# A change to a kernel

A Trainium2 kernel in raw Bass. Each change is traced through the code before it is run; then its result is given, and at the end why.

## The inputs

From the reference program:

~~~python
kernel_name = 'mk_xattn_ffn_d1_seqx_r8_c8a8ea'
~~~

The reference program's inputs, by name, type and shape:

~~~text
x: float32 [4, 256, 256]
ctx_1024: float32 [4, 256, 128]
fside_BxSx2_0: float32 [4, 256, 2]
L0_xattn_Wq: float32 [256, 256]
L0_xattn_Wkv: float32 [128, 512]
L0_xattn_Wout: float32 [256, 256]
L0_xattn_bout: float32 [256]
L0_ffn_gate_w: float32 [256, 8]
L0_ffn_up_w: float32 [256, 1024]
L0_ffn_down_w: float32 [1024, 256]
L0_ffn_expert_weight: float32 [256, 256]
L0_ffn_ln_gamma: float32 [256]
L0_ffn_ln_beta: float32 [256]
~~~

## The kernel

This version passes the check below. Parts that the changes do not touch are left out, as marked.

~~~python
import numpy as np
import concourse.bass as bass
from concourse import mybir
from contextlib import ExitStack
PE_ORDER = """
id.3@0 id.3@0 id.3@0 id.3@0 id.3@0 id.3@0 cT.0@0 id.3@1 id.3@1 id.3@1 id.3@1 id.3@1 xT.0.0@1 TR.0@2 K.0@3 id.3@4
id.3@4 id.3@4 id.3@4 xT.0.1@4 Q.0.0@5 V.0@6 Q.0.1@7 TR.1@0 id.3@1 id.3@1 cT.1@1 id.3@2 TR.2@2 xT.1.0@3 B.0.1@45
B.0.4@23 B.0.3@76 B.0.2@01 B.0.6@45 B.0.5@26 V.1@1 MT.0@0 Q.1.0@4 TR.3@6 xT.2.0@1 MT.1@0 K.1@7 id.3@3 cT.2@3 id.3@2
B.1.7@2140 B.2.8@5637 Q.2.0@4 MT.2@2 K.2@1 MT.3@7 id.3@3 xT.3.0@3 B.3.9@0645 B.4.10@2731 PV.0@4 B.5.11@6052
B.6.12@3741 id.3@2 id.3@2 id.3@2 B.7.13@2057 B.8.14@1634 MT.4@7 Q.3.0@2 MT.5@7 PV.1@3 PV.2@1 B.9.15@6027 PV.3@4
B.10.16@3526 MT.6@1 o.0@7 id.3@0 id.3@0 B.11.17@0463 B.12.18@5217 id.3@6 MT.7@6 aT.0@0 PV.4@4 B.14.20@7530 W.0@6
MT.8@1 B.13.19@2405 PV.5@3 B.15.21@7614 B.16.22@0235 MT.9@1 PV.6@7 B.17.23@3014 PV.7@2 B.18.24@5640 B.19.25@3721
x2T.0@0 o.1@5 MT.10@6 PV.8@2 B.20.26@7460 MT.11@1 E.0@3 aT.1@5 B.21.27@0721 PV.9@6 B.22.28@4532 MT.12@7 W.1@1 id.3@6
B.23.29@6247 B.24.30@3015 MT.13@4 PV.10@2 B.25.31@5067 PV.11@3 B.26.32@1426 id.3@5 V.2@5 MT.14@3 x2T.1@7
B.28.34@0241 PV.12@6 B.27.33@3712 up0.0@0 MT.15@6 B.29.35@5231 PV.13@4 B.30.36@7603 MT.16@5 cT.3@1 E.1@4 o.2@0
B.31.37@7635 up1.0@2 MT.17@1 B.32.38@3760 PV.14@4 B.34.40@5120 B.33.39@7634 MT.18@2 PV.15@1 B.35.41@7324
B.36.42@6501 K.3@4 aT.2@7 o.3@3 V.3@2 MT.19@5 B.37.43@0674 up2.0@1 MT.20@5 up3.0@4 W.2@2 B.39.45@3517 B.38.44@6402
PV.16@7 PV.17@4 PV.18@2 B.40.46@6053 B.41.47@7214 aT.3@5 dna.0@6 MT.21@0 PV.19@3 B.42.48@4752 W.3@0 dnb.0 o.4@5
dna.1@7 MT.22@3 B.44.50@1042 PV.20@6 B.43.49@5341 MT.23@2 dnb.1 aT.4@6 MT.24@1 B.46.52@5342 B.45.51@0761 W.4@2
x2T.2@6 PV.21@7 B.47.53@3425 B.48.54@0167 MT.25@5 E.2@4 x2T.3@0 B.49.55@7521 PV.22@3 B.50.56@6027 MT.26@5 E.3@1
x2T.4@4 B.51.57@3026 PV.23@5 PV.24@2 B.52.58@0374 B.53.59@5612 MT.27@7 up0.1@3 MT.28@6 B.54.60@1745 PV.25@0
B.55.61@2634 up2.1@5 MT.29@4 B.56.62@6732 PV.26@1 B.57.63@4536 up1.1@2 MT.30@1 up3.1@3 o.5@4 PV.27@0 B.58.64@6257
B.60.0@34 B.59.0@01 dna.2@7 MT.31@2 aT.5@5 dnb.2 W.5@1 B.64.0@25 B.61.0@06 B.63.0@47 B.62.0@31 dna.3@5 x2T.5@2 E.4@4
o.6@7 PV.29@3 PV.30@1 PV.28@6 PV.31@0 aT.6@7 dnb.3 E.5@3 W.6@1 o.7@2 up1.2@7 aT.7@0 up3.2@6 up0.2@1 W.7@2 up2.2@0
dna.4@7 dna.5@4 x2T.6@6 dnb.4 x2T.7@1 E.6@2 up0.3@5 up2.3@0 up1.3@6 dnb.5 E.7@7 up3.3@1 dna.7@5 dna.6@3 dnb.6 dnb.7
"""
DVE_ORDER = """
bn1.0.0 bn1.0.1 ang nm1.0.0 nm1.0.1 bn1.1.0 dK.k.0 pad.k.0 dQ.q.0.0 pad.q.0.0 lo.k.0 bn1.2.0 bn1.3.0 dQ.q.0.1 rd.0.2
rd.0.3 rd.1.0 rd.1.3 rd.0.1 rd.0.0 rd.2.0 rd.2.3 rd.1.2 rd.1.1 rd.2.2 dQ.q.1.0 rd.2.1 dK.k.1 rd.3.2 rd.3.1 rd.3.0
rd.3.3 dQ.q.2.0 dK.k.2 rd.4.2 rd.4.3 rd.4.0 rd.4.1 rd.5.3 rd.5.2 rd.5.1 rd.5.0 rd.6.3 pad.q.2.0 rd.6.0 pad.k.2
dQ.q.3.0 rd.6.1 rd.6.2 rd.7.2 rd.7.3 rd.7.1 rd.7.0 do.0 rd.8.2 rd.8.1 rd.8.3 rd.8.0 rd.9.1 rd.9.0 dW.0 bn2.0 rd.9.2
rd.9.3 rd.10.2 rd.10.0 rd.10.3 rd.10.1 rd.11.3 nm2.0 rd.11.2 rd.11.1 rd.12.2 rd.11.0 rd.12.3 do.1 rd.12.1 rd.12.0
dE.0 rd.13.2 rd.13.3 rd.13.1 rd.13.0 dW.1 rd.14.2 rd.14.1 rd.14.3 rd.14.0 rd.15.2 bn2.1 rd.15.3 rd.15.0 nm2.1
rd.15.1 rd.16.1 rd.16.3 rd.16.2 rd.16.0 rd.17.2 rd.17.3 rd.17.0 rd.17.1 dE.1 rd.18.2 do.2 rd.18.3 rd.18.1 rd.18.0
rd.19.0 rd.19.2 rd.19.3 rd.19.1 rd.20.3 rd.20.2 rd.20.0 dK.k.3 rd.20.1 rd.21.3 do.3 pad.k.3 sq1.0 rd.21.2 dW.2
rd.22.3 rd.21.1 bn2.2 rd.21.0 nm2.2 rd.22.2 rd.22.0 rd.22.1 rd.23.3 sq3.0 rd.23.0 rd.23.2 dW.3 rd.23.1 bn2.3 dy.0
do.4 nm2.3 rd.24.0 rd.24.1 rd.24.3 rd.24.2 dy.1 rd.25.1 rd.25.2 rd.25.0 dW.4 rd.25.3 bn2.4 rd.26.3 rd.26.1 rd.26.2
rd.26.0 rd.27.2 dE.2 rd.27.3 nm2.4 rd.27.0 dE.3 rd.28.2 rd.27.1 rd.28.3 bn3.0 rd.28.0 rd.29.2 rd.28.1 rd.29.3 bn3.1
rd.29.0 rd.29.1 yg.1 rd.30.3 rd.30.2 yg.0 rd.30.0 rd.30.1 rd.31.2 rd.31.3 do.5 sq3.1 rd.31.1 rd.31.0 fin.0 dy.2
bn3.2 dW.5 bn2.5 nm2.5 fin.1 do.6 dW.6 dE.5 dE.4 do.7 bn2.6 nm2.6 dW.7 dy.3 bn3.3 yg.2 fin.2 sq3.2 bn2.7 sq2.2 nm2.7
dy.4 yg.3 dE.6 fin.3 dy.5 sq0.3 dE.7 bn3.4 sq3.3 sq2.3 bn3.5 yg.5 yg.4 fin.5 fin.4 dy.6 bn3.6 yg.6 dy.7 bn3.7 fin.6
yg.7 fin.7
"""
ACT_ORDER = """
ldx.0.0 ldpos probe ldwq ldx.3.0 stackk.0 acT.0 sin.0 wpermk axT.0.0 aTR.0 wpermq sin.1 axT.0.1 sc.k.0.6 hi.k.0
sc.q.0.0.7 sc.k.0.1 aTR.2 axT.1.0 aV.0 aTR.1 acT.1 hi.q.0.1 sc.q.0.1.3 ldc.2 sc.k.0.0 exptab aV.1 aMT.0 sc.q.0.1.4
axT.2.0 aMT.1 sc.q.0.1.0 aTR.3 acT.2 ex.0.0 ex.0.1 ldvec.0 hi.q.1.0 hi.k.1 ex.0.3 ex.0.2 aMT.2 aMT.3 axT.3.0 ex.1.1
ex.1.0 ex.1.2 ex.1.3 aPV.0 sc.q.1.0.4 ex.2.1 ex.2.3 ex.2.0 ex.2.2 ex.3.0 sc.k.1.5 aMT.4 ex.3.2 ex.3.3 ex.3.1
sc.k.1.4 hi.q.2.0 aMT.5 aPV.1 lddown.2 ldexpert.0 ex.4.0 aPV.2 ex.4.1 aPV.3 ex.4.2 ex.4.3 aMT.6 ex.5.0 ex.5.1 ex.5.2
aaT.0 aMT.7 hi.k.2 ex.5.3 aPV.4 ex.6.3 ex.6.2 sc.q.2.0.3 aMT.8 ex.6.1 ex.6.0 aPV.5 ex.7.0 ex.7.2 aMT.9 ex.7.3 ex.7.1
ex.8.1 ex.8.0 aPV.6 aPV.7 ex.8.2 ex.8.3 ex.9.1 aMT.10 ax2.0 ex.9.0 ex.9.2 aPV.8 aMT.11 ex.9.3 aaT.1 aE.0 ex.10.1
ldvec.1 sc.k.2.3 aPV.9 ex.10.2 aMT.12 ex.10.0 ex.10.3 ex.11.1 ex.11.3 ex.11.0 ex.11.2 aMT.13 aPV.10 hi.q.3.0 ex.12.0
aPV.11 ex.12.1 ex.12.3 ex.12.2 aMT.14 ax2.1 ex.13.3 ex.13.2 aPV.12 aV.2 ex.13.0 sc.q.3.0.4 ex.13.1 aMT.15 aup0.0
ex.14.0 aPV.13 ex.14.2 ex.14.3 aMT.16 ex.14.1 acT.3 ex.15.0 ex.15.1 aE.1 aMT.17 aup1.0 ex.15.3 ex.15.2 aPV.14
ex.16.3 ex.16.0 aMT.18 ex.16.1 ex.16.2 aPV.15 ex.17.0 ex.17.1 ex.17.3 ex.17.2 aaT.2 aMT.19 sc.q.3.0.1 aV.3 aMT.20
aup2.0 hi.k.3 ex.18.1 aup3.0 ex.18.0 ex.18.3 ex.18.2 sc.k.3.2 ex.19.1 ex.19.0 aPV.16 aPV.18 aPV.17 ex.19.2 ex.19.3
sc.k.3.5 ex.20.0 aaT.3 ex.20.1 aMT.21 ex.20.3 aPV.19 sc.q.3.0.0 ex.20.2 aMT.22 ex.21.2 aPV.20 ex.21.0 ex.21.1 aMT.23
ex.21.3 aaT.4 aMT.24 ex.22.1 ex.22.3 ex.22.2 ex.22.0 ax2.2 aPV.21 ex.23.1 ex.23.2 aMT.25 ex.23.3 ex.23.0 ax2.3
ex.24.0 ex.24.1 aE.2 aPV.22 ex.24.3 ex.24.2 aMT.26 ex.25.1 ex.25.0 ax2.4 aPV.23 aE.3 aPV.24 ex.25.3 ex.26.1 aMT.27
ex.26.0 ex.25.2 aMT.28 aup0.1 ex.27.1 ex.26.3 ex.27.0 ex.26.2 aMT.29 aup2.1 ex.27.2 aPV.26 ex.28.0 aPV.25 aup1.1
# ... lines 61 to 64 left out
POOL_ORDER = """
ident stackq.0 stackk.1 rs1.0.0 rs1.0.1 rs1.1.0 vconst.1 vconst.0 nm1.1.0 rs1.2.0 rs1.3.0 pad.q.0.1 lo.q.0.1 nm1.2.0
stackq.1 nm1.3.0 pad.q.1.0 pad.k.1 lo.k.1 lo.q.1.0 xb.0 stackq.3 mh.4 stackq.2 xb.2 mh.5 mh.6 mh.7 xb.3 mh.8 lo.k.2
rs2.0 mh.9 lo.q.2.0 mh.10 pad.q.3.0 mh.11 mh.12 mh.13 mh.14 rs2.1 mh.15 lo.q.3.0 xb.1 x2b.0 mh.16 mh.17 mh.18 sq0.0
mh.19 mh.20 lo.k.3 rs2.2 sq2.0 mh.21 rs2.3 mh.22 x2b.3 x2b.1 mh.23 mh.24 mh.25 mh.26 rs2.4 mh.27 mh.28 x2b.2 mh.29
sq0.1 mh.30 rs3.0 sq1.1 rs3.1 sq2.1 mh.31 rs2.5 x2b.4 rs3.2 rs2.6 x2b.5 sq1.2 sq0.2 rs3.3 rs2.7 x2b.6 sq1.3 rs3.4
rs3.5 x2b.7 rs3.6 rs3.7
"""
SP_ORDER = """
# ... lines 74 to 80 left out
def items(text):
    return [tuple(int(w) if w.isdigit() else w for w in item.partition("@")[0].split(".")) for item in text.split()]
def banks_of(text):
    return [[int(d) for d in item.partition("@")[2]] for item in text.split()]
def xattn_ffn_kernel(nc, x, ctx_in, pos, Wq, Wkv, Wout, bout, gate_w, up_w, down_w, expert_w,
                     gamma, beta, out):
    f32, f32r = mybir.dt.float32, mybir.dt.float32r
    ALU, ACT, AX = mybir.AluOpType, mybir.ActivationFunctionType, mybir.AxisListType
    P = 128
    B, N, D = x.shape
    CD = ctx_in.shape[2]
    HD = 8
    T = N // P
    U = B * T
    KC = D // P
    F = up_w.shape[1]
    FT = F // P
    E = gate_w.shape[1]
    HG = 4
    NM = 4
    G = 2 * NM
    Q = P // HG
    EPS = 1e-5
    SCALE = float(1.0 / np.sqrt(np.float32(HD)))
    FREQ1 = float(np.float32(10000.0) ** np.float32(-0.5))
    NBANK = 8
    MROW = 14
    PLAIN = 4
    MAGIC = 1.5 * 2.0 ** 23
    NPROBS, NNEG = 4, 3
    NUP = 4
    pe_order, dve_order, act_order, pool_order, sp_order = (
        items(text) for text in (PE_ORDER, DVE_ORDER, ACT_ORDER, POOL_ORDER, SP_ORDER))
    def burst_units(e):
        units = []
        if e[1]:
            k = e[1] - 1
            units += [("ST", k // 2, 2 * (k % 2) + r) for r in range(2)]
        if e[2]:
            k = e[2] - 1
            units += [("S", k // 2, 2 * ((k + 1) % 2) + r) for r in range(2)]
        return units
    def units_of(e):
        if e[0] == "B":
            return burst_units(e)
        return [] if e[0] == "dnb" else [("dn",) + e[1:]] if e[0] == "dna" else [e]
    BANK, TURN, FILLER, used = {}, {}, [], [0] * NBANK
    for e, banks in zip(pe_order, banks_of(PE_ORDER)):
        if e[0] == "id":
            FILLER.append((banks[0], used[banks[0]]))
            continue
        for unit, bank_no in zip(units_of(e), banks, strict=True):
            BANK[unit], TURN[unit] = bank_no, used[bank_no]
            used[bank_no] += 1
    S_NO = {u[1:]: k for k, u in enumerate(u for u in BANK if u[0] == "S")}
    ST_NO = {u[1:]: k for k, u in enumerate(u for u in BANK if u[0] == "ST")}
    LAST_RD = {e[1]: ("S",) + e[1:] for e in dve_order if e[0] == "rd"}
    LAST_EX = {e[1]: ("ST",) + e[1:] for e in act_order if e[0] == "ex"}
    FULL = {}
    for e in pe_order:
        if e[0] not in ("B", "dna", "id"):
            FULL[("dn",) + e[1:] if e[0] == "dnb" else e] = len(FULL) + 1
    tokens_of = lambda b: [(0, P), (P, N)] if b == 0 else [(0, N)]
    JOBS = {"k": [("k", b) for b in range(B)],
            "q": [("q", b, p) for b in range(B) for p in range(len(tokens_of(b)))]}
    def job(e):
        return e[1:]
    def parts_of(j):
        return 2 if j == ("q", 0, 0) else 6
    def jobs_before(e):
        return [j for j in JOBS[e[1]] if j[1] == e[2] - 1]
    NTH, counted = {}, {}
    for e in dve_order + act_order + pool_order:
        NTH[e] = counted.setdefault(e[0], 0) + 1
        counted[e[0]] += 1
    def tiles_of(e):
        if e[0] in ("rs2", "rs3"):
            return e[1], e[1] + 1
        b, p = e[1], e[2]
        return (p, p + 1) if b == 0 else (T * b, T * (b + 1))
    BN_AT = {}
    for k, e in enumerate(dve_order):
        if e[0] in ("bn1", "bn2", "bn3"):
            for u in range(*tiles_of(e)) if e[0] == "bn1" else (e[1],):
                BN_AT[int(e[0][2]) - 1, u] = (k, u)
    def cols(e):
        return slice(*tokens_of(e[2])[e[3]]) if e[1] == "q" else slice(0, N)
    with ExitStack() as stack:
        def sb(name, shape, dt=f32):
            return stack.enter_context(nc.sbuf_tensor(name, shape, dt))
        def bank(name):
            return stack.enter_context(nc.psum_tensor(name, [P, 512], f32))
        def sem(name):
            return stack.enter_context(nc.semaphore(name))
# ... lines 175 to 181 left out
        wout = sb("wout", [P, KC, D])
        up = sb("up", [P, KC, F])
        expert = sb("expert", [P, KC, D + E])
        down = sb("down", [P, FT, D])
        bout_sb = sb("bout_sb", [P, D])
        gamma_sb = sb("gamma_sb", [P, D])
        beta_sb = sb("beta_sb", [P, D])
        ident = sb("ident", [P, P])
        neg_half = sb("neg_half", [P, T])
        consts = sb("consts", [P, 5])
        table_probe = sb("table_probe", [P, 1])
        A = 4 * U
        ang, turns, wrap = (sb(n, [P, A]) for n in ("ang", "turns", "wrap"))
        arg = sb("arg", [P, U, 2, HG, 4])
        trig = sb("trig", [P, U, 2, P])
        ones = sb("ones", [P, 1])
        table = sb("table", [P, B, 2, N])
        stats, mv = sb("stats", [P, 3, U, 6]), sb("mv", [P, 3, U, 2])
        var_eps, rstd = sb("var_eps", [P, 3, U]), sb("rstd", [P, 3, U])
        xn = sb("xn", [P, T, D])
        xnT = sb("xnT", [P, KC, N])
        cT = sb("cT", [P, N])
        by_cos, by_sin, rotated = ({w: sb(f"{n}_{w}", [P, 2, N]) for w in "kq"} for n in ("by_cos", "by_sin", "rotated"))
        hi = {w: sb(f"hi_{w}", [P, 2, N], f32r) for w in "kq"}
        lo = {w: sb(f"lo_{w}", [P, 2, N], f32r) for w in "kq"}
        kstack = [sb(f"kstack{i}", [P, G, N], f32r) for i in range(2)]
        qstack = [sb(f"qstack{i}", [P, G, N], f32r) for i in range(B)]
        vaug = [sb(f"vaug{i}", [P, T, NM * HG, 6 * HD]) for i in range(2)]
        mneg = [sb(f"mneg{i}", [P, HG, 2]) for i in range(NNEG)]
        mnat = [sb(f"mnat{i}", [P, HG, 2, 2]) for i in range(2)]
        mT = [sb(f"mT{i}", [2 * HG * 2, P], f32r) for i in range(2)]
        mT_plain = [sb(f"mT_plain{i}", [HG * 2, P]) for i in range(2)]
        probs = [sb(f"probs{i}", [P, HG, 2, T, P]) for i in range(NPROBS)]
        oT = [sb(f"oT{i}", [P, NM, P]) for i in range(2)]
        rden = sb("rden", [P, 2, 4 * HD])
        attn = [sb(f"attn{i}", [P, D]) for i in range(2)]
        attnT = [sb(f"attnT{i}", [P, KC, P]) for i in range(2)]
# ... lines 219 to 221 left out
        route = sb("route", [P, U])
        moe = [sb(f"moe{i}", [P, D]) for i in range(2)]
        whole = [sb(f"whole{i}", [P, 2, T * P]) for i in range(2)]
        inner = trig[:].rearrange("p u s r -> p (u s r)").rearrange("p (f n) -> p f n", f=FT)
        y = [sb(f"y{i}", [P, D]) for i in range(2)]
        ps = [bank(f"ps{i}") for i in range(NBANK)]
        ld_x = {(b, p): sem(f"ld_x{b}{p}") for b in range(B) for p in range(len(tokens_of(b)))}
        ld_c = [sem(f"ld_c{b}") for b in range(B)]
        ld_pos, ld_wq, ld_wkv = (sem(s) for s in ("ld_pos", "ld_wq", "ld_wkv"))
        ld_vec = [sem(f"ld_{n}") for n in ("bout", "gamma", "beta")]
        ld_up, ld_wout, ld_expert, ld_down = (sem(s) for s in ("ld_up", "ld_wout", "ld_expert", "ld_down"))
        ident_ready, ones_ready = sem("ident_ready"), sem("ones_ready")
        k_const = [sem(f"k_const{i}") for i in range(2)]
        q_const = [sem(f"q_const{i}") for i in range(B)]
        v_const = [sem(f"v_const{i}") for i in range(2)]
        arg_ready, trig_ready = sem("arg_ready"), sem("trig_ready")
        wk_ready, wq_ready = sem("wk_ready"), sem("wq_ready")
        mv_ready = [sem(f"mv_ready{i}") for i in range(3)]
        rstd_ready = [sem(f"rstd_ready{i}") for i in range(3)]
        xn_ready, x2n_ready = sem("xn_ready"), sem("x2n_ready")
        bg_full = sem("bg_full")
        bank_free = [sem(f"bank_free{i}") for i in range(NBANK)]
        rotated_ready, hi_ready, lo_ready = (
            {j: sem(n + "_" + "".join(map(str, j))) for w in "kq" for j in JOBS[w]}
            for n in ("rotated_ready", "hi_ready", "lo_ready"))
        k_sent = [sem(f"k_sent{b}") for b in range(B)]
        k_plain = sem("k_plain")
        q_sent = {(b, p): sem(f"q_sent{b}{p}") for b in range(B) for p in range(len(tokens_of(b)))}
        s_full, st_full, mnat_ready = sem("s_full"), sem("st_full"), sem("mnat_ready")
        m_sent = [sem(f"m_sent{i}") for i in range(2)]
        xb_ready, x2b_ready, route_ready = sem("xb_ready"), sem("x2b_ready"), sem("route_ready")
        square_ready = [sem(f"square_ready{g}") for g in range(NUP)]
        gained_ready, fin_ready = sem("gained_ready"), sem("fin_ready")
        out_done = sem("out_done")
        dve_chain, pool_chain = sem("dve_chain"), sem("pool_chain")
        def bg(e):
            return ps[BANK[e]]
        def filled(eng, e):
            eng.wait_ge(bg_full, FULL[e])
        def emptied(ins, e):
            return ins.then_inc(bank_free[BANK[e]], 1)
        def taken(eng, e):
            eng.wait_ge(bank_free[BANK[e]], TURN[e] + 1)
        def strip(i):
            return slice(Q * i, Q * (i + 1))
        def place(M):
            return M // (T * NM), M // NM % T, M % NM
        def tile(t):
            return slice(t * P, (t + 1) * P)
        def x_n(w, n):
            return w[:, 0:2 * n].rearrange("p (x n) -> p x n", x=2)
        def sent_before(eng, w, b):
            if b >= 1 and w == "k":
                eng.wait_ge(k_sent[b - 1], 96)
            elif b >= 1:
                for p in range(len(tokens_of(b - 1))):
                    eng.wait_ge(q_sent[b - 1, p], 16 * parts_of(("q", b - 1, p)))
        def turn_pairs(eng, e):
            w, b, n = e[1], e[2], cols(e)
            taken(eng, ("K", b) if w == "k" else ("Q", b, e[3]))
            if b == 1:
                eng.wait_ge(k_plain if w == "k" else q_sent[0, 0], 32)
            for before in jobs_before(e):
                if parts_of(before) == 6:
                    eng.wait_ge(lo_ready[before], 1)
            r, c, d = rotated[w], by_cos[w], by_sin[w]
            ins = eng.tensor_tensor(r[:, 0, n], c[:, 0, n], d[:, 1, n], ALU.subtract)
            ins = eng.tensor_tensor(r[:, 1, n], c[:, 1, n], d[:, 0, n], ALU.add)
            ins.then_inc(rotated_ready[job(e)], 1)
        def low_part(eng, e):
            w, b, n = e[1], e[2], cols(e)
            eng.wait_ge(hi_ready[job(e)], 1)
            sent_before(eng, w, b)
            eng.tensor_tensor(lo[w][:, :, n], rotated[w][:, :, n], hi[w][:, :, n].bitcast(f32), ALU.subtract)\
                .then_inc(lo_ready[job(e)], 1)
        def to_stack(eng, e, waited):
            w, b, c = e[1], e[2], e[-1]
            n = cols(e)
            if c >= 6:
                to, const, sent = (kstack[1], k_const[1], k_plain) if w == "k" else (qstack[0], q_const[0], q_sent[0, 0])
                if (e[1:-1], "plain") not in waited:
                    waited.add((e[1:-1], "plain"))
                    eng.wait_ge(rotated_ready[job(e[:-1])], 1)
                    eng.wait_ge(const, 1)
                eng.dma_start(to[c % 2::8, :, n].bitcast(f32), rotated[w][:, c % 2, n]).then_inc(sent, 16)
                return
            high = c < 4
            stacks, const = (kstack, k_const) if w == "k" else (qstack, q_const)
            at = b % len(stacks)
            copy = (0, 1, 2)[c // 2] if w == "k" else (0, 2, 1)[c // 2]
            half = c % 2
            if (e[1:-1], high) not in waited:
                waited.add((e[1:-1], high))
                eng.wait_ge((hi_ready if high else lo_ready)[job(e[:-1])], 1)
                eng.wait_ge(const[at], 1)
                if w == "k" and b >= 1:
                    last = PLAIN if b == 1 else T * NM * (b - 1)
                    eng.wait_ge(st_full, max(ST_NO[M, i] for M in range(last) for i in range(HG)) + 1)
# ... lines 320 to 322 left out
        def square(eng, e):
            g, v = int(e[0][2]), e[1]
            taken(eng, (f"up{g}", v))
            if v == 0:
                for b in range(B):
                    filled(eng, ("TR", b))
            else:
                for t in range(T):
                    filled(eng, ("dn", T * (v - 1) + t))
            h = whole[g % 2][:]
            eng.tensor_tensor(inner[:, 2 * g:2 * g + 2, :], h, h, ALU.mult).then_inc(square_ready[g], 1)
        def order_wk(eng, copy):
            eng.wait_ge(ld_wkv, 16)
            for half in range(2):
                to = wk_rows[:, half, :].rearrange("p (i a g) -> p i a g", i=HG, a=4)
                of = wkv[:, 0:D].rearrange("p (i g a x) -> p i a g x", i=HG, g=G, a=4)[..., half]
                copy(to, of).then_inc(wk_ready, 1)
        def order_wq(eng, copy):
            eng.wait_ge(ld_wq, 16)
            for k in range(KC):
                for half in range(2):
                    to = wq_rows[:, k, half, :].rearrange("p (i a g) -> p i a g", i=HG, a=4)
                    of = wq[:, k, :].rearrange("p (i g a x) -> p i a g x", i=HG, g=G, a=4)[..., half]
                    copy(to, of).then_inc(wq_ready, 1)
        def norm_on_dve(dve, to, source, i, u):
            return dve.scalar_tensor_tensor(out=to, in0=source, scalar=mv[:, i, u, 0:1],
                                            in1=rstd[:, i, u:u + 1].broadcast_to((P, D)),
                                            op0=ALU.subtract, op1=ALU.mult)
        def norm(eng, to, source, i, u):
            return eng.tensor_scalar(to, source, mv[:, i, u, 0:1], rstd[:, i, u:u + 1], ALU.subtract, ALU.mult)
        block = stack.enter_context(nc.Block())
# ... lines 354 to 356 left out
        def load(eng, e):
# ... lines 358 to 376 left out
            elif what == "ldexpert":
                to, of = ((expert[:, :, 0:D], expert_w), (expert[:, :, D:D + E], gate_w))[e[1]]
                eng.dma_start(to, by_rows(of)).then_inc(ld_expert, 16)
            elif what == "ldup":
                k = e[1]
                eng.dma_start(up[:, k, :], up_w[k * P:(k + 1) * P, :]).then_inc(ld_up, 16)
            elif what == "lddown":
                f = slice(2 * e[1], 2 * e[1] + 2)
                eng.dma_start(down[:, f, :], by_rows(down_w)[:, f, :]).then_inc(ld_down, 16)
            elif what == "ldvec":
                v, to = ((bout, bout_sb), (gamma, gamma_sb), (beta, beta_sb))[e[1]]
                eng.dma_start(to[:], v.rearrange("(a d) -> a d", a=1).broadcast_to((P, D))).then_inc(ld_vec[e[1]], 16)
        @block.sync
        def _(sp):
            waited = set()
            for e in sp_order:
# ... lines 393 to 397 left out
                elif what == "sM":
                    M = e[1]
# ... lines 400 to 403 left out
                    else:
                        to, of = qstack[b][MROW::Q // 2], mT[M % 2][:].bitcast(f32)
                    sp.dma_start(to[:, 2 * m:2 * m + 2, tile(t)].bitcast(f32), of).then_inc(m_sent[M % 2], 16)
                elif what == "out":
                    u = e[1]
                    sp.wait_ge(fin_ready, NTH["fin", u])
                    sp.dma_start(out[u // T].rearrange("(p t) d -> p t d", t=T)[:, u % T, :], x_sb[:, u, :])\
                        .then_inc(out_done, 16)
            sp.wait_ge(out_done, 16 * U)
        @block.gpsimd
        def _(pool):
            chain = [0]
            def link(ins):
                chain[0] += 1
                ins.then_inc(pool_chain, 1)
                pool.wait_ge(pool_chain, chain[0])
            for e in pool_order:
                what = e[0]
# ... lines 422 to 436 left out
                elif what in ("rs1", "rs2", "rs3"):
                    i = int(what[2]) - 1
                    a, z = tiles_of(e)
                    pool.wait_ge(mv_ready[i], sum(1 for v in range(U) if BN_AT[i, v] <= BN_AT[i, z - 1]))
                    link(pool.tensor_scalar(var_eps[:, i, a:z], mv[:, i, a:z, 1], EPS, None, ALU.add))
                    pool.tensor_tensor(rstd[:, i, a:z], var_eps[:, i, a:z], neg_half[:, 0:z - a], ALU.pow)\
# ... lines 443 to 466 left out
                elif what == "mh":
                    M = e[1]
# ... lines 469 to 473 left out
                    link(pool.tensor_scalar(high.bitcast(f32r), of, 1.0, 0.0, ALU.mult, ALU.add))
                    pool.tensor_tensor(low.bitcast(f32r), of, high, ALU.subtract).then_inc(mnat_ready, 1)
                elif what == "x2b":
                    u = e[1]
                    pool.wait_ge(ld_vec[2], 16)
                    pool.wait_ge(x2n_ready, NTH["nm2", u])
                    pool.tensor_tensor(x_sb[:, u, :], x_sb[:, u, :], beta_sb[:], ALU.add).then_inc(x2b_ready, 1)
                elif what in ("sq0", "sq1", "sq2", "sq3"):
                    square(pool, e)
        @block.scalar
        def _(act):
            waited, probs_free = set(), set()
            def copy(e, to, of):
                filled(act, e)
                emptied(act.activation(to, of, ACT.Copy), e)
            for e in act_order:
# ... lines 490 to 547 left out
                elif what == "aMT":
                    M = e[1]
# ... lines 550 to 563 left out
                elif what == "aPV":
                    M = e[1]
# ... lines 566 to 582 left out
                    copy(("x2T", u), x2nT[v % 2][:, :, tile(u % T)], bg(("x2T", u))[:, 0:D].rearrange("p (k n) -> p k n", k=KC))
                elif what == "aE":
                    u = e[1]
                    act.wait_ge(route_ready, NTH["dE", u])
                    if u >= 2:
                        taken(act, ("dn", u - 2))
# ... lines 589 to 599 left out
        def _(dve):
            chain, split = [0], set()
            def link(ins):
                chain[0] += 1
                ins.then_inc(dve_chain, 1)
                dve.wait_ge(dve_chain, chain[0])
            def mean_variance(source, i, u):
                link(dve.bn_stats(stats[:, i, u, :], source))
                dve.bn_aggr(mv[:, i, u, :], stats[:, i, u, :]).then_inc(mv_ready[i], 1)
            def angles():
                a = ang[:]
# ... lines 611 to 633 left out
                ins = dve.scalar_tensor_tensor(out=wrap[:], in0=a, scalar=-1.0, in1=a, op0=ALU.mult, op1=ALU.max)
                ins.then_inc(dve_chain, 1)
                chain[0] += 1
                dve.tensor_tensor(arg[:, :, 0, :, :], by_strip(a), by_strip(a), ALU.max)
                dve.wait_ge(dve_chain, chain[0])
                dve.tensor_tensor(arg[:, :, 1, :, :], by_const(4), by_strip(wrap[:]), ALU.subtract).then_inc(arg_ready, 1)
            for e in dve_order:
# ... lines 641 to 658 left out
                elif what in ("dK", "dQ"):
# ... lines 660 to 669 left out
                    dve.tensor_tensor(c[:, :, n], bank_, by(0), ALU.mult)
                    emptied(dve.tensor_tensor(d[:, :, n], bank_, by(1), ALU.mult), src)
                elif what == "pad":
                    turn_pairs(dve, e)
                elif what == "lo":
                    low_part(dve, e)
                elif what == "rd":
                    M, i = e[1], e[2]
                    k = S_NO[M, i]
                    dve.wait_ge(s_full, k + 1)
                    if M >= NNEG and M not in split:
                        split.add(M)
                        if M - NNEG < PLAIN:
                            filled(dve, ("MT", M - NNEG))
                        else:
                            dve.wait_ge(mnat_ready, NTH["mh", M - NNEG])
                    emptied(dve.tensor_reduce(mneg[M % NNEG][:, i, :],
                                              bg(("S", M, i))[:].rearrange("p (s k) -> p s k", s=2),
                                              AX.X, ALU.max, negate=True), ("S", M, i))
                elif what == "do":
                    u = e[1]
                    filled(dve, ("o", u))
                    if u >= 2:
                        filled(dve, ("aT", u - 2))
                    o = bg(("o", u))[:].rearrange("p (h r) -> p h r", r=2 * HD)
                    link(dve.reciprocal(rden[:, u % 2, :], o[:, :, HD]))
                    emptied(dve.tensor_tensor(attn[u % 2][:].rearrange("p (h d) -> p h d", d=HD), o[:, :, 0:HD],
                                              rden[:, u % 2, :].unsqueeze(2).broadcast_to((P, 4 * HD, HD)), ALU.mult),
                            ("o", u))
                elif what == "dW":
                    u = e[1]
                    filled(dve, ("W", u))
                    dve.wait_ge(xb_ready, NTH["xb", u // T])
                    emptied(dve.tensor_tensor(x_sb[:, u, :], bg(("W", u))[:, 0:D], x_sb[:, u, :], ALU.add), ("W", u))
                elif what == "bn2":
                    u = e[1]
                    taken(dve, ("W", u))
                    mean_variance(x_sb[:, u, :], 1, u)
                elif what == "nm2":
                    u = e[1]
                    dve.wait_ge(rstd_ready[1], NTH["rs2", u])
                    if u >= 2:
                        filled(dve, ("x2T", u - 2))
                    norm_on_dve(dve, x2n[u % 2][:], x_sb[:, u, :], 1, u).then_inc(x2n_ready, 1)
                elif what == "dE":
                    u = e[1]
                    filled(dve, ("E", u))
                    link(dve.max(top8[:, u, :], bg(("E", u))[:, D:D + E]))
                    dve.tensor_tensor(route[:, u:u + 1], top8[:, u, 0:1], top8[:, u, 1:2], ALU.add)\
                        .then_inc(route_ready, 1)
                elif what in ("sq0", "sq1", "sq2", "sq3"):
                    square(dve, e)
                elif what == "dy":
                    u = e[1]
                    filled(dve, ("dn", u))
                    taken(dve, ("E", u))
                    if u >= 2:
                        dve.wait_ge(fin_ready, NTH["fin", u - 2])
                    emptied(dve.tensor_tensor(y[u % 2][:], bg(("dn", u))[:, 0:D], moe[u % 2][:], ALU.add), ("dn", u))
                elif what == "bn3":
                    u = e[1]
                    taken(dve, ("dn", u))
                    mean_variance(y[u % 2][:], 2, u)
                elif what == "yg":
                    u = e[1]
                    dve.wait_ge(ld_vec[1], 16)
                    dve.wait_ge(mv_ready[2], NTH["bn3", u])
                    dve.scalar_tensor_tensor(out=y[u % 2][:], in0=y[u % 2][:], scalar=mv[:, 2, u, 0:1], in1=gamma_sb[:],
                                             op0=ALU.subtract, op1=ALU.mult).then_inc(gained_ready, 1)
                elif what == "fin":
                    u = e[1]
                    dve.wait_ge(gained_ready, NTH["yg", u])
                    dve.wait_ge(rstd_ready[2], NTH["rs3", u])
                    dve.wait_ge(x2b_ready, NTH["x2b", u])
                    dve.scalar_tensor_tensor(out=x_sb[:, u, :], in0=y[u % 2][:], scalar=rstd[:, 2, u:u + 1],
                                             in1=x_sb[:, u, :], op0=ALU.mult, op1=ALU.add).then_inc(fin_ready, 1)
        @block.tensor
        def _(pe):
            met = {}
            def once(signal, value):
                if met.get(signal.name, 0) < value:
                    met[signal.name] = value
                    pe.wait_ge(signal, value)
            def read_out(e):
                once(bank_free[BANK[e]], TURN[e] + 1)
            def begin(e):
                if TURN[e]:
                    once(bank_free[BANK[e]], TURN[e])
            def transposes(e, blocks):
                begin(e)
                at = 0
                for block_, rows in blocks:
                    ins = pe.transpose(bg(e)[0:rows, at:at + P], block_, ident[:])
                    at += P
                ins.then_inc(bg_full, 1)
            def product(to, lhs, rhs):
                for k in range(len(lhs)):
                    ins = pe.matmul(to, lhs[k], rhs[k], start=(k == 0), stop=(k == len(lhs) - 1))
                return ins
            def plain_wait(M, i):
                b, t, _ = place(M)
                if M < PLAIN:
                    once(k_plain, 32)
                    once(q_sent[0, 0], 32)
                else:
                    once(k_sent[b], 96)
                    once(q_sent[b, t if b == 0 else 0], 96)
                begin(("S", M, i))
            def rows_of(M, i, s):
                b, t, m = place(M)
                q = qstack[b][strip(i), 2 * m + s, tile(t)]
                if M < PLAIN:
                    return q.bitcast(f32), kstack[1][strip(i), 2 * m + s, :].bitcast(f32)
                return q, kstack[b % 2][strip(i), 2 * m + s, :]
            def plain(M, i, s):
                q, k = rows_of(M, i, s)
                return pe.matmul(bg(("S", M, i))[:, s * N:(s + 1) * N], q, k, start=(s == 0), stop=(s == 1))
            def transposed_wait(M, i):
                once(m_sent[M % 2], 16 * (M // 2 + 1))
                begin(("ST", M, i))
            def transposed(M, i, s, k):
                at = (s * T + k) * P
                queries, keys = rows_of(M, i, s)
                return pe.matmul(bg(("ST", M, i))[:, at:at + P], keys[:, tile(k)], queries,
                                 start=(s == 0 and k == 0), stop=(s == 1 and k == 1))
            fillers = 0
            once(ident_ready, 1)
            for e in pe_order:
# ... lines 798 to 829 left out
                elif what == "K":
# ... lines 831 to 834 left out
                    for half in range(2):
                        ins = product(bg(e)[:, half * N:(half + 1) * N], [wk_rows[:, half, :]], [cT[:]])
                    ins.then_inc(bg_full, 1)
                elif what == "V":
                    b = e[1]
# ... lines 840 to 842 left out
                    for t in range(T):
                        ins = product(bg(e)[:, t * D:(t + 1) * D], [cT[:, tile(t)]], [wkv[:, D:2 * D]])
                    ins.then_inc(bg_full, 1)
                elif what == "xT":
                    b, p = e[1], e[2]
                    once(xn_ready, NTH["nm1", b, p] if b == 0 else b + 2)
                    transposes(e, [(xn[:, t, tile(k)], P) for k in range(KC) for t in ((p,) if b == 0 else range(T))])
                elif what == "Q":
# ... lines 851 to 856 left out
                    for half in range(2):
                        ins = product(bg(e)[:, half * w:(half + 1) * w], [wq_rows[:, k, half, :] for k in range(KC)],
                                      [xnT[:, k, n] for k in range(KC)])
                    ins.then_inc(bg_full, 1)
                elif what == "MT":
                    M = e[1]
# ... lines 863 to 868 left out
                elif what == "PV":
                    M = e[1]
                    b, t, m = place(M)
                    read_out(LAST_EX[M])
                    read_out(("V", b))
                    begin(e)
                    for s in range(2):
                        for k in range(T):
                            for i in range(HG):
                                ins = pe.matmul(bg(e)[strip(i), 0:P], vaug[b % 2][:, k, NM * i + m, 2 * HD * s:2 * HD * s + Q],
                                                probs[M % NPROBS][:, i, s, k, :],
                                                start=(s == 0 and k == 0), stop=(s == 1 and k == T - 1))
                    ins.then_inc(bg_full, 1)
                elif what == "o":
                    u = e[1]
# ... lines 884 to 886 left out
                elif what == "aT":
                    u = e[1]
                    read_out(("o", u))
                    transposes(e, [(attn[u % 2][:, tile(k)], P) for k in range(KC)])
                elif what == "W":
                    u = e[1]
                    read_out(("aT", u))
                    once(ld_wout, 16 * NM)
                    begin(e)
                    product(bg(e)[:, 0:D], [attnT[u % 2][:, k, :] for k in range(KC)], [wout[:, k, :] for k in range(KC)])\
                        .then_inc(bg_full, 1)
                elif what == "x2T":
                    u = e[1]
                    once(x2n_ready, NTH["nm2", u])
                    transposes(e, [(x2n[u % 2][:, tile(k)], P) for k in range(KC)])
                elif what == "E":
                    u = e[1]
                    read_out(("x2T", u))
                    once(ld_expert, 32)
                    begin(e)
                    product(bg(e)[:, 0:D + E], [x2nT[u // T % 2][:, k, tile(u % T)] for k in range(KC)],
                            [expert[:, k, :] for k in range(KC)]).then_inc(bg_full, 1)
                elif what in ("up0", "up1", "up2", "up3"):
                    g, v = int(what[2]), e[1]
                    for t in range(T):
                        read_out(("x2T", T * v + t))
                    once(ld_up, 16 * KC)
                    begin(e)
                    for f in range(2):
                        ins = product(bg(e)[:, f * N:(f + 1) * N], [up[:, k, tile(2 * g + f)] for k in range(KC)],
                                      [x2nT[v % 2][:, k, :] for k in range(KC)])
                    ins.then_inc(bg_full, 1)
                elif what in ("dna", "dnb"):
                    u = e[1]
                    groups = (0, 1) if what == "dna" else (2, 3)
                    for g in groups:
                        once(square_ready[g], u // T + 1)
                    if what == "dna":
                        once(ld_down, 64)
                        begin(("dn", u))
                    for f in range(2 * groups[0], 2 * groups[-1] + 2):
                        ins = pe.matmul(bg(("dn", u))[:, 0:D], inner[:, f, tile(u % T)], down[:, f, :],
                                        start=(f == 0), stop=(f == FT - 1))
                    if what == "dnb":
                        ins.then_inc(bg_full, 1)
_INS = ["x", "ctx_1024", "fside_BxSx2_0", "L0_xattn_Wq", "L0_xattn_Wkv", "L0_xattn_Wout", "L0_xattn_bout",
        "L0_ffn_gate_w", "L0_ffn_up_w", "L0_ffn_down_w", "L0_ffn_expert_weight", "L0_ffn_ln_gamma",
        "L0_ffn_ln_beta"]
def kernel(**inputs):
    import numpy as _np
    import concourse.bacc as _bacc
    from concourse import mybir as _mybir
    from concourse.bass_utils import run_bass_kernel_spmd as _run
    nc = _bacc.Bacc("TRN2", target_bir_lowering=False, num_devices=1)
    arrays, args = {}, []
    for name in _INS:
        a = _np.ascontiguousarray(inputs[name])
        arrays[f"in_{name}"] = a
        args.append(nc.dram_tensor(f"in_{name}", a.shape, _mybir.dt.from_np(a.dtype), kind="ExternalInput").ap())
    result = nc.dram_tensor("result", inputs["x"].shape, _mybir.dt.float32, kind="ExternalOutput").ap()
    xattn_ffn_kernel(nc, *args, result)
    r = _run(nc, [arrays], core_ids=[0])
    return r.results[0]["result"]
~~~

## The check

Each version is built for the chip and then run in the instruction-level simulator with its race detector on. The run must end, and the outputs must be finite and agree with the reference within bounds. A version can fail by a data race, a semaphore race, a deadlock, NaN or inf, wrong values, a read of memory that it has not written, or a refusal by the build. The simulator fills memory that was never written with NaN and refuses most reads of bytes that still belong to an earlier tile.

## Change 1, to the kernel above

~~~diff
--- before.py
+++ after.py
@@ -22,7 +22,7 @@
 B.55.61@2634 up2.1@5 MT.29@4 B.56.62@6732 PV.26@1 B.57.63@4536 up1.1@2 MT.30@1 up3.1@3 o.5@4 PV.27@0 B.58.64@6257
 B.60.0@34 B.59.0@01 dna.2@7 MT.31@2 aT.5@5 dnb.2 W.5@1 B.64.0@25 B.61.0@06 B.63.0@47 B.62.0@31 dna.3@5 x2T.5@2 E.4@4
 o.6@7 PV.29@3 PV.30@1 PV.28@6 PV.31@0 aT.6@7 dnb.3 E.5@3 W.6@1 o.7@2 up1.2@7 aT.7@0 up3.2@6 up0.2@1 W.7@2 up2.2@0
-dna.4@7 dna.5@4 x2T.6@6 dnb.4 x2T.7@1 E.6@2 up0.3@5 up2.3@0 up1.3@6 dnb.5 E.7@7 up3.3@1 dna.7@5 dna.6@3 dnb.6 dnb.7
+dna.4@7 dna.5@4 x2T.6@6 dnb.4 x2T.7@1 E.6@2 up0.3@5 up2.3@0 up1.3@6 dnb.5 E.7@7 up3.3@1 dna.7@54 dna.6@3 dnb.6 dnb.7
 """
 DVE_ORDER = """
 bn1.0.0 bn1.0.1 ang nm1.0.0 nm1.0.1 bn1.1.0 dK.k.0 pad.k.0 dQ.q.0.0 pad.q.0.0 lo.k.0 bn1.2.0 bn1.3.0 dQ.q.0.1 rd.0.2
@@ -38,8 +38,8 @@
 rd.26.0 rd.27.2 dE.2 rd.27.3 nm2.4 rd.27.0 dE.3 rd.28.2 rd.27.1 rd.28.3 bn3.0 rd.28.0 rd.29.2 rd.28.1 rd.29.3 bn3.1
 rd.29.0 rd.29.1 yg.1 rd.30.3 rd.30.2 yg.0 rd.30.0 rd.30.1 rd.31.2 rd.31.3 do.5 sq3.1 rd.31.1 rd.31.0 fin.0 dy.2
 bn3.2 dW.5 bn2.5 nm2.5 fin.1 do.6 dW.6 dE.5 dE.4 do.7 bn2.6 nm2.6 dW.7 dy.3 bn3.3 yg.2 fin.2 sq3.2 bn2.7 sq2.2 nm2.7
-dy.4 yg.3 dE.6 fin.3 dy.5 sq0.3 dE.7 bn3.4 sq3.3 sq2.3 bn3.5 yg.5 yg.4 fin.5 fin.4 dy.6 bn3.6 yg.6 dy.7 bn3.7 fin.6
-yg.7 fin.7
+dy.4 yg.3 dE.6 fin.3 dy.5 sq0.3 dE.7 bn3.4 sq3.3 sq2.3 bn3.5 yg.5 yg.4 fin.5 fin.4 dy.6 bn3.6 yg.6 dy.7 bn3.7 yg.7
+fin.6 fin.7
 """
 ACT_ORDER = """
 ldx.0.0 ldpos probe ldwq ldx.3.0 stackk.0 acT.0 sin.0 wpermk axT.0.0 aTR.0 wpermq sin.1 axT.0.1 sc.k.0.6 hi.k.0
@@ -123,7 +123,9 @@
     def units_of(e):
         if e[0] == "B":
             return burst_units(e)
-        return [] if e[0] == "dnb" else [("dn",) + e[1:]] if e[0] == "dna" else [e]
+        if e[0] == "dna":
+            return [("dn", e[1])] if e[1] < U - 1 else [("dn", e[1]), ("dn_last",)]
+        return [] if e[0] == "dnb" else [e]
     BANK, TURN, FILLER, used = {}, {}, [], [0] * NBANK
     for e, banks in zip(pe_order, banks_of(PE_ORDER)):
         if e[0] == "id":
@@ -197,6 +199,7 @@
         ones = sb("ones", [P, 1])
         table = sb("table", [P, B, 2, N])
         stats, mv = sb("stats", [P, 3, U, 6]), sb("mv", [P, 3, U, 2])
+        part_stats = sb("part_stats", [P, 2, 6])
         var_eps, rstd = sb("var_eps", [P, 3, U]), sb("rstd", [P, 3, U])
         xn = sb("xn", [P, T, D])
         xnT = sb("xnT", [P, KC, N])
@@ -251,6 +254,7 @@
         m_sent = [sem(f"m_sent{i}") for i in range(2)]
         xb_ready, x2b_ready, route_ready = sem("xb_ready"), sem("x2b_ready"), sem("route_ready")
         square_ready = [sem(f"square_ready{g}") for g in range(NUP)]
+        first_columns = sem("first_columns")
         gained_ready, fin_ready = sem("gained_ready"), sem("fin_ready")
         out_done = sem("out_done")
         dve_chain, pool_chain = sem("dve_chain"), sem("pool_chain")
@@ -262,6 +266,10 @@
             return ins.then_inc(bank_free[BANK[e]], 1)
         def taken(eng, e):
             eng.wait_ge(bank_free[BANK[e]], TURN[e] + 1)
+        def parts_of_y(u):
+            if u < U - 1:
+                return [(("dn", u), slice(0, D))]
+            return [(("dn", u), slice(0, D // 2)), (("dn_last",), slice(D // 2, D))]
         def strip(i):
             return slice(Q * i, Q * (i + 1))
         def place(M):
@@ -721,15 +729,27 @@
                     square(dve, e)
                 elif what == "dy":
                     u = e[1]
-                    filled(dve, ("dn", u))
                     taken(dve, ("E", u))
                     if u >= 2:
                         dve.wait_ge(fin_ready, NTH["fin", u - 2])
-                    emptied(dve.tensor_tensor(y[u % 2][:], bg(("dn", u))[:, 0:D], moe[u % 2][:], ALU.add), ("dn", u))
+                    for of, c in parts_of_y(u):
+                        if c.stop < D:
+                            dve.wait_ge(first_columns, 1)
+                        else:
+                            filled(dve, ("dn", u))
+                        emptied(dve.tensor_tensor(y[u % 2][:, c], bg(of)[:, c], moe[u % 2][:, c], ALU.add), of)
+                        if c.stop < D:
+                            taken(dve, of)
+                            dve.bn_stats(part_stats[:, 0, :], y[u % 2][:, c])
                 elif what == "bn3":
                     u = e[1]
-                    taken(dve, ("dn", u))
-                    mean_variance(y[u % 2][:], 2, u)
+                    of, c = parts_of_y(u)[-1]
+                    taken(dve, of)
+                    if u < U - 1:
+                        mean_variance(y[u % 2][:], 2, u)
+                    else:
+                        link(dve.bn_stats(part_stats[:, 1, :], y[u % 2][:, c]))
+                        dve.bn_aggr(mv[:, 2, u, :], part_stats[:].rearrange("p n s -> p (n s)")).then_inc(mv_ready[2], 1)
                 elif what == "yg":
                     u = e[1]
                     dve.wait_ge(ld_vec[1], 16)
@@ -923,12 +943,14 @@
                         once(square_ready[g], u // T + 1)
                     if what == "dna":
                         once(ld_down, 64)
-                        begin(("dn", u))
-                    for f in range(2 * groups[0], 2 * groups[-1] + 2):
-                        ins = pe.matmul(bg(("dn", u))[:, 0:D], inner[:, f, tile(u % T)], down[:, f, :],
-                                        start=(f == 0), stop=(f == FT - 1))
-                    if what == "dnb":
-                        ins.then_inc(bg_full, 1)
+                    for to, c in parts_of_y(u):
+                        if what == "dna":
+                            begin(to)
+                        for f in range(2 * groups[0], 2 * groups[-1] + 2):
+                            ins = pe.matmul(bg(to)[:, c], inner[:, f, tile(u % T)], down[:, f, c],
+                                            start=(f == 0), stop=(f == FT - 1))
+                        if what == "dnb":
+                            ins.then_inc(bg_full if c.stop == D else first_columns, 1)
 _INS = ["x", "ctx_1024", "fside_BxSx2_0", "L0_xattn_Wq", "L0_xattn_Wkv", "L0_xattn_Wout", "L0_xattn_bout",
         "L0_ffn_gate_w", "L0_ffn_up_w", "L0_ffn_down_w", "L0_ffn_expert_weight", "L0_ffn_ln_gamma",
         "L0_ffn_ln_beta"]
~~~

### Trace

1. Hunks in order.
 - PE_ORDER: `dna.7@5` becomes `dna.7@54`, naming PSUM banks 5 and 4.
 - DVE_ORDER: `yg.7` now stands before `fin.6`.
 - `units_of`: `dna` for the last tile gives two units, `("dn", 7)` and `("dn_last",)`.
 - New SBUF tensor `part_stats` [P, 2, 6].
 - New semaphore `first_columns`.
 - New helper `parts_of_y`, splitting D at D // 2 for u = 7.
 - `dy`: the add is split, with a `bn_stats` between the parts. `bn3`: u = 7 aggregates two records.
 - `dna`/`dnb`: matmuls loop over the parts, with separate completion increments.

2. Tables. With four batches of two tiles, U = 8 is set before the loop that calls `units_of`. `items` cuts at "@", so the entry is ("dna", 7); `banks_of` gives [5, 4]. `units_of` returns two units, which satisfies `strict=True`. For `dnb.7` both lists are empty. For u = 0..6 one unit meets one digit. `FULL` is built from `pe_order` without `dna` and numbers `("dn", 7)` at `dnb`, so it is unchanged. `S_NO` and `ST_NO` filter on "S" and "ST", and the new key enters neither.

3. Bank 4. Its previous printed user is `dna.5@4`. Call that turn n; `dn_last` gets n + 1. `begin(to)` waits for `bank_free[4] >= n + 1`, reached by `emptied(..., of)` in dy.5, the only reader of that bank's dn.5. Does a later entry use bank 4? The final line has 7, 4, 6, 1, 2, 5, 0, 6, 7, 1, then 54 and 3, so none does. Bank 5's previous user is `up0.3@5`, released by aup0.3, and its turn number is unchanged.

4. Could the new wait close a cycle? PE in dna.7 needs dy.5. DVE order there is `dy.4 yg.3 dE.6 fin.3 dy.5 sq0.3 dE.7`. dy.5 needs dn.5 filled (`dnb.5`, before dna.7 on PE), E.5 released by ScalarE, and fin.3. E.5 and the tensor work behind fin.3 stand earlier in PE_ORDER. Moreover dna.7 already needed sq0.3, which comes after dy.5 on DVE. The added wait asks for nothing later than an existing one, so no cycle arises.

5. Accumulation. D is 32 heads times 8 = 256 (`rden` is 4 * HD = 32 wide, each head giving HD columns), so the parts are 0:128 and 128:256, and FT is 8.
 - dna.7: f = 0..3 into bank 5 columns 0:128, start at f = 0; then f = 0..3 into bank 4 columns 128:256, start at f = 0.
 - dna.6 and dnb.6 run wholly in bank 3.
 - dnb.7: f = 4..7 into bank 5, stop at 7; then the same into bank 4.
 Can one start erase the other's partial? The Trainium skill's PSUM page says the first matmul clears bits over the bank holding the output. The groups have separate banks, and no foreign matmul enters banks 4 or 5 between. `down[:, f, c]` matches the output columns. The sums are complete.

6. Completion. After the bank 5 group the last matmul increments `first_columns` to 1; after the bank 4 group `c.stop == D` increments `bg_full`. For u = 0..6 the only part has stop = D, so `bg_full` still rises once per tile and `FULL` stays right. `first_columns` has one increment and one wait of 1, so that wait is unambiguous.

7. dy.7. First it waits on E.7 released, so both halves of `moe[1]` are written, and on `fin_ready >= NTH["fin", 5]`, so y[1]'s old reader is done. It waits for `first_columns`, then reads bank 5 and writes y[1] columns 0:128. PE may then be writing bank 4, another bank. `taken(dve, of)` waits for that add before `bn_stats` reads its result. Then `filled` covers bank 4, and the second add writes columns 128:256, disjoint from what `bn_stats` reads. Each add has one PSUM input and one SBUF input, all fp32 and 128 columns wide. At u = 3, the single slice 0:256 reproduces the old instructions; only the order of waits differs.

8. bn3.7. `parts_of_y(7)[-1]` is `("dn_last",)` with 128:256; `taken` waits for turn n + 2 on bank 4, from the second add. `link(bn_stats(...))` writes record 1 and waits on `dve_chain`. Then `bn_aggr` reads both records. Record 0 has no increment of its own: is it finished? Two later DVE instructions, the second add and the record 1 stats, have completed and been waited on. The skill's TensorE page calls the DVE queue strict FIFO, and its VectorE page says a semaphore or one intervening operation removes the stale read. Record 0 is covered by both.

9. Values. Each `bn_stats` writes six values over 128 elements; `[P, 2, 6]` flattened as (n s) is contiguous, 12 values per partition. Equal-sized records combine to the mean and variance of 256 columns. Existing calls aggregate a six-value record, and two concatenated records have the same layout. Both are written before the read, so no NaN fill is met. `mv[:, 2, 7, :]` is written and `mv_ready[2]` rises to 8, which `rs3.7` counts.

10. The moved `yg.7`. It waits for `mv_ready[2]` at `NTH["bn3", 7]` = 8, so `bn_aggr` is complete, and so are both `bn_stats` reads of y[1]. It overwrites y[1] in place while fin.6 will read y[0], so no clash. `gained_ready`: yg.6 is increment 7 and yg.7 increment 8. fin.6 asks for 7 with yg.7 issued ahead. Could yg.7 be the one that meets it? Both increments come from DVE in FIFO order, so the seventh is yg.6's. fin.7 asks for 8.

11. Later users of fin.6. Fin order is still 5, 4, 6, 7, so `NTH` values hold for SP's output waits. Pool runs `rs3.6 rs3.7`, needing mv counts 7 and 8, neither dependent on fin.6. dy.7 depends on fin.5, already issued. The delay blocks nobody in a ring.

12. Space and hidden lines. `part_stats` adds 48 bytes per partition; the total cannot be formed because allocations are left out. One more semaphore brings the count to 105, with 256 on the core, of which some are reserved. The hidden parts of `angles`, `load` and `to_stack` concern other phases.

13. Weighing. No fault was found. The riskiest access is `bn_aggr` reading record 0 without a private semaphore; the `link` on the later record 1 instruction closes it. The second risk is reuse of bank 4, closed by `begin(to)` with its turn. The forecast is that the version will pass.

Verdict before the run: it passes the check (chance of passing: 91 in 100).

### Result

The version passed the check. It also gave the right result on a Trainium2 chip.

## Why change 1 passed

A near version failed with a data race:

~~~text
PsumBankConflict: PSUM bank conflict (core 0): DVE READ(ps5) and the earlier PE WRITE(ps5) both use PSUM bank 5, partitions 0-31, and nothing orders them: the earlier instruction is PE instruction #1707 and engine DVE is only synchronized with PE instructions through #1703.
Prior Instruction I-4274 :  PE Matmult out=[dt.float32@ps5_set+128:[[512, 128], [1, 128]]] in=[dt.float32@down_set+1920:[[2048, 128], [1, 128]], dt.float32@trig_set+1920:[[2048, 128], [1, 128]]] start_tensor_calc=False stop_tensor_calc=True tile_size=(128, 128) tile_position=(0, 0)  update:S[bg_full]++1
[cut]
~~~

From that version to this one:

~~~diff
--- before.py
+++ after.py
@@ -23,5 +23,5 @@
 B.60.0@34 B.59.0@01 dna.2@7 MT.31@2 aT.5@5 dnb.2 W.5@1 B.64.0@25 B.61.0@06 B.63.0@47 B.62.0@31 dna.3@5 x2T.5@2 E.4@4
 o.6@7 PV.29@3 PV.30@1 PV.28@6 PV.31@0 aT.6@7 dnb.3 E.5@3 W.6@1 o.7@2 up1.2@7 aT.7@0 up3.2@6 up0.2@1 W.7@2 up2.2@0
-dna.4@7 dna.5@4 x2T.6@6 dnb.4 x2T.7@1 E.6@2 up0.3@5 up2.3@0 up1.3@6 dnb.5 E.7@7 up3.3@1 dna.7@5 dna.6@3 dnb.6 dnb.7
+dna.4@7 dna.5@4 x2T.6@6 dnb.4 x2T.7@1 E.6@2 up0.3@5 up2.3@0 up1.3@6 dnb.5 E.7@7 up3.3@1 dna.7@54 dna.6@3 dnb.6 dnb.7
 """
 DVE_ORDER = """
@@ -124,5 +124,7 @@
         if e[0] == "B":
             return burst_units(e)
-        return [] if e[0] == "dnb" else [("dn",) + e[1:]] if e[0] == "dna" else [e]
+        if e[0] == "dna":
+            return [("dn", e[1])] if e[1] < U - 1 else [("dn", e[1]), ("dn_last",)]
+        return [] if e[0] == "dnb" else [e]
     BANK, TURN, FILLER, used = {}, {}, [], [0] * NBANK
     for e, banks in zip(pe_order, banks_of(PE_ORDER)):
@@ -265,6 +267,8 @@
         def taken(eng, e):
             eng.wait_ge(bank_free[BANK[e]], TURN[e] + 1)
-        def column_parts(u):
-            return [slice(0, D)] if u < U - 1 else [slice(0, D // 2), slice(D // 2, D)]
+        def parts_of_y(u):
+            if u < U - 1:
+                return [(("dn", u), slice(0, D))]
+            return [(("dn", u), slice(0, D // 2)), (("dn_last",), slice(D // 2, D))]
         def strip(i):
             return slice(Q * i, Q * (i + 1))
@@ -729,23 +733,21 @@
                     if u >= 2:
                         dve.wait_ge(fin_ready, NTH["fin", u - 2])
-                    for c in column_parts(u):
+                    for of, c in parts_of_y(u):
                         if c.stop < D:
                             dve.wait_ge(first_columns, 1)
                         else:
                             filled(dve, ("dn", u))
-                        ins = dve.tensor_tensor(y[u % 2][:, c], bg(("dn", u))[:, c], moe[u % 2][:, c], ALU.add)
+                        emptied(dve.tensor_tensor(y[u % 2][:, c], bg(of)[:, c], moe[u % 2][:, c], ALU.add), of)
                         if c.stop < D:
-                            ins.then_inc(dve_chain, 1)
-                            chain[0] += 1
-                            dve.wait_ge(dve_chain, chain[0])
+                            taken(dve, of)
                             dve.bn_stats(part_stats[:, 0, :], y[u % 2][:, c])
-                    emptied(ins, ("dn", u))
                 elif what == "bn3":
                     u = e[1]
-                    taken(dve, ("dn", u))
-                    if len(column_parts(u)) == 1:
+                    of, c = parts_of_y(u)[-1]
+                    taken(dve, of)
+                    if u < U - 1:
                         mean_variance(y[u % 2][:], 2, u)
                     else:
-                        link(dve.bn_stats(part_stats[:, 1, :], y[u % 2][:, column_parts(u)[1]]))
+                        link(dve.bn_stats(part_stats[:, 1, :], y[u % 2][:, c]))
                         dve.bn_aggr(mv[:, 2, u, :], part_stats[:].rearrange("p n s -> p (n s)")).then_inc(mv_ready[2], 1)
                 elif what == "yg":
@@ -942,9 +944,10 @@
                     if what == "dna":
                         once(ld_down, 64)
-                        begin(("dn", u))
-                    for c in column_parts(u):
+                    for to, c in parts_of_y(u):
+                        if what == "dna":
+                            begin(to)
                         for f in range(2 * groups[0], 2 * groups[-1] + 2):
-                            ins = pe.matmul(bg(("dn", u))[:, c], inner[:, f, tile(u % T)], down[:, f, c],
-                                            start=(f == 0 and c.start == 0), stop=(f == FT - 1 and c.stop == D))
+                            ins = pe.matmul(bg(to)[:, c], inner[:, f, tile(u % T)], down[:, f, c],
+                                            start=(f == 0), stop=(f == FT - 1))
                         if what == "dnb":
                             ins.then_inc(bg_full if c.stop == D else first_columns, 1)
~~~

The risky place is dy.7. After `dve.wait_ge(first_columns, 1)`, VectorE reads columns 0:128 of tile 7 while TensorE may still be issuing f = 4..7 for columns 128:256.

The near version kept both halves in `bg(("dn", u))`, bank 5. Its message names a PE write to `ps5_set+128` that updates `bg_full`: instruction #1707, with DVE synchronized only through #1703. The difference is 4, the four matmuls of the second half in `dnb`. The columns were disjoint, but the bank and quadrants were the same.

The deciding rule comes from the message, and the Trainium skill's PSUM page agrees: two engines must be ordered per bank and quadrant, not per address.

Here `dna.7@54` and `("dn_last",)` put the second half in bank 4. `begin(to)` waits until dy.5 has released that bank. The first add touches bank 5 only, whose last matmul raised `first_columns`. The second add reads bank 4 after `filled(dve, ("dn", u))`. Each half has its own `start=(f == 0)` in its own bank, so neither clears the other's written bits.

The trace in hindsight. The forecast was right. Step 7 decided it: with `first_columns` met, "PE may then be writing bank 4, another bank", which is exactly what the near version lacked. Steps 3 and 5 support it with the turn on bank 4 and the separate accumulation groups. Recounted: yg.6 is increment 7, fin.5 is increment 5, and bn3.7 is count 8. Step 7's "both halves of `moe[1]` are written" rests on the left-out rest of `aE`, and step 12 on unseen allocations. The pass settles the doubts about record 0 and the moved `yg.7` for the simulator, and the chip's right result agrees.

To carry over. When a reader is let in after the first columns of a PSUM result, check that the columns still being written lie in another bank (or at least another quadrant). Then check that the added bank has its own start flag, wait and release.
